# A change to a kernel

A Trainium2 kernel in raw Bass. Each change is traced through the code before it is run; then its result is given, and at the end why.

## The inputs

From the reference program:

~~~python
kernel_name = 'mk_macaron_d1_jaxref_r8_92c561'
_drawn_inputs = setup_inputs
def setup_inputs(seed: int=0):
    np.random.seed(seed)
    _w = jnp.asarray
    def _L0_attn_setup():
        import jax, jax.numpy as jnp
        import numpy as np
        B, L, D_INNER, N_STATE, DT_RANK = (2, 128, 256, 16, 64)
        key = jax.random.key(seed)
        k0, k1, k2, k3 = jax.random.split(key, 4)
        x = jax.random.normal(k0, (B, L, D_INNER), dtype=jnp.float32)
        W_x = jax.random.normal(k1, (DT_RANK + 2 * N_STATE, D_INNER), dtype=jnp.float32) * 0.02
        W_dt = jax.random.uniform(k2, (D_INNER, DT_RANK), minval=-0.1, maxval=0.1, dtype=jnp.float32)
        inv_dt_min = float(np.log(np.expm1(0.001)))
        inv_dt_max = float(np.log(np.expm1(0.1)))
        b_dt = jax.random.uniform(k3, (D_INNER,), minval=inv_dt_min, maxval=inv_dt_max, dtype=jnp.float32)
        A_log = jnp.log(jnp.broadcast_to(jnp.arange(1, N_STATE + 1, dtype=jnp.float32), (D_INNER, N_STATE)))
        D = jnp.ones((D_INNER,), dtype=jnp.float32)
        return {'x': x, 'W_x': W_x, 'W_dt': W_dt, 'b_dt': b_dt, 'A_log': A_log, 'D': D}
    _L0_attn_in = _L0_attn_setup()
    def _L0_ffn_setup():
        import jax, jax.numpy as jnp
        import numpy as np
        SEQ, BS, D, F, E = (128, 2, 256, 256, 8)
        key = jax.random.key(seed)
        ks = jax.random.split(key, 8)
        s = 0.02
        return {'hidden_states': jax.random.normal(ks[0], (SEQ, BS, D), jnp.float32), 'router_w': jax.random.normal(ks[1], (D, E), jnp.float32) * s, 'gate_w': jax.random.normal(ks[2], (E, D, F), jnp.float32) * s, 'up_w': jax.random.normal(ks[3], (E, D, F), jnp.float32) * s, 'down_w': jax.random.normal(ks[4], (E, F, D), jnp.float32) * s, 'shared_gate_w': jax.random.normal(ks[5], (D, F), jnp.float32) * s, 'shared_up_w': jax.random.normal(ks[6], (D, F), jnp.float32) * s, 'shared_down_w': jax.random.normal(ks[7], (F, D), jnp.float32) * s}
    _L0_ffn_in = _L0_ffn_setup()
    _d = {'L0_attn_x': _L0_attn_in['x'], 'L0_attn_W_x': _L0_attn_in['W_x'], 'L0_attn_W_dt': _L0_attn_in['W_dt'], 'L0_attn_b_dt': _L0_attn_in['b_dt'], 'L0_attn_A_log': _L0_attn_in['A_log'], 'L0_attn_D': _L0_attn_in['D'], 'L0_ffn_router_w': _L0_ffn_in['router_w'], 'L0_ffn_gate_w': _L0_ffn_in['gate_w'], 'L0_ffn_up_w': _L0_ffn_in['up_w'], 'L0_ffn_down_w': _L0_ffn_in['down_w'], 'L0_ffn_shared_gate_w': _L0_ffn_in['shared_gate_w'], 'L0_ffn_shared_up_w': _L0_ffn_in['shared_up_w'], 'L0_ffn_shared_down_w': _L0_ffn_in['shared_down_w']}
    _x0 = _d['L0_attn_x']
    _d['L0_attn_x'] = jax.random.normal(jax.random.fold_in(jax.random.key(seed), 1), (4, 512, 256), dtype=_x0.dtype)
    del _x0
    return _d
def setup_inputs(seed=0):
    import zlib
    import numpy as np
    out = dict(_drawn_inputs(seed))
    spreads = {'L0_attn_D': (1.0, 0.2)}
    factors = {'L0_attn_W_x': 4.722,
     'L0_attn_W_dt': 8.0,
     'L0_attn_b_dt': 7.197,
     'L0_attn_A_log': 6.79,
     'L0_ffn_router_w': 8.0,
     'L0_ffn_gate_w': 8.0,
     'L0_ffn_up_w': 8.0,
     'L0_ffn_down_w': 8.0,
     'L0_ffn_shared_gate_w': 4.54,
     'L0_ffn_shared_up_w': 4.483,
     'L0_ffn_shared_down_w': 4.482}
    for name, (base, spread) in spreads.items():
        noise = np.random.default_rng([zlib.crc32(name.encode()), seed]).standard_normal(out[name].shape)
        drawn = base * np.exp(spread * noise) if base else spread * noise
        out[name] = jnp.asarray(drawn.astype(out[name].dtype))
    for name, factor in factors.items():
        out[name] = (out[name] * factor).astype(out[name].dtype)
    return out
~~~

## The kernel

This version passes the check below. Parts that the changes do not touch are left out, as marked.

~~~python
from contextlib import ExitStack
import concourse.bass as bass
from concourse import mybir
ALU = mybir.AluOpType
ACT = mybir.ActivationFunctionType
AX = mybir.AxisListType
F32 = mybir.dt.float32
BF16 = mybir.dt.bfloat16
I32 = mybir.dt.int32
U32 = mybir.dt.uint32
P = 128
LN_EPS = 1e-5
def macaron_kernel(nc, x, w_xT, w_dtT, b_dt, a_log, d_skip, router_w, gate_w, up_w, down_w,
                   sh_gate_w, sh_up_w, sh_down_w, out):
    BATCH, L, D = x.shape
    E, _, F = gate_w.shape
    R = w_dtT.shape[0]
    N = a_log.shape[1]
    KC = D // P
    LT = L // P
    GT = BATCH * LT
    TOK = GT * P
    RUNS = 2
    NR = GT + E - 1
    WIDE = (D + 2, 2 * D + 2)
    XR = 7
    AHEAD = 3
    RING = 4
    TURNS = 3
    STATES = BATCH * N
    BY_DVE = (((2, 2, 2, 1, 1, 2, 2, 2, 0, 0, 0, 1, 0, 1, 0, 1),) + ((1, 1, 2, 1, 1, 2, 2, 2, 0, 0, 0, 1, 0, 1, 0, 1),) * 2
              + ((1, 1, 2, 1, 1, 1, 1, 0, 1, 1, 1, 0, 1, 1, 1, 1),))
# ... lines 33 to 38 stand in the diff
    row_tiles = [t.rearrange("(t p) w -> p t w", p=P) for t in rows]
    rest = nc.dram_tensor("rest", [TOK, D], F32, kind="Internal").ap()
    rest_tiles = rest.rearrange("(t p) d -> p t d", p=P)
    token_out = nc.dram_tensor("token_out", [TOK, D], F32, kind="Internal").ap()
    c_dram = nc.dram_tensor("c_dram", [BATCH, N, L], F32, kind="Internal").ap()
    out_flat = out.rearrange("b l d -> (b l) d")
    token_out_tiles = token_out.rearrange("(t p) d -> p t d", p=P)
    with ExitStack() as ctx:
        def sb(name, shape, dt=F32):
            return ctx.enter_context(nc.sbuf_tensor(name, shape, dt))
        def sem(name):
            return ctx.enter_context(nc.semaphore(name))
        x_sb = sb("x_sb", [P, GT, D])
        xn_no = sb("xn_no", [P, GT, D + 2])
        xnT = sb("xnT", [P, KC, TOK])
# ... lines 54 to 62 stand in the diff
        a_neg = sb("a_neg", [P, KC, N])
        dt_sb = sb("dt_sb", [P, KC, 2 * L])
        dtx_t = sb("dtx_t", [P, 2, LT, D])
        ident = sb("ident", [P, P])
        before = sb("before", [P, P], BF16)
        ones = sb("ones", [P, P], BF16)
        neg_half = sb("neg_half", [P, LT])
# ... lines 70 to 100 left out
        w_exp = sb("w_exp", [P, KC, L])
        tt = sb("tt", [P, 2, 4, P])
        th = sb("th", [P, 2, F])
        q_sb = sb("q_sb", [P, 2, F])
        h_sb = sb("h_sb", [P, 2, F])
        y_sb = sb("y_sb", [P, 4, D])
        da = sb("da", [P, RING, KC, L])
        hs = sb("hs", [P, RING, KC, L])
        dbx_t = sb("dbx_t", [P, TURNS, LT, D])
        gs = sb("gs", [P, 2, KC, L])
        c_sb = sb("c_sb", [P, RING, L])
        xn = xn_no[:, :, 0:D]
        sh_th = hs[:, 0]
        sh_q = hs[:, 1]
        sh_h = gs
        xr = da[:].rearrange("p u k t -> p (u k t)")[:, 0:XR * WIDE[1]].rearrange("p (u w) -> p u w", u=XR)
        of_place = dbx_t[:, 0].rearrange("p i d -> p (i d)").bitcast(BF16).rearrange("p (i q) -> p i q", i=GT)
# ... lines 118 to 124 stand in the diff
        last = dbx_t[:, 1].rearrange("p i d -> p (i d)").rearrange("p (k t) -> p k t", k=KC)
        pair = [ctx.enter_context(nc.psum_tensor(f"bank{2 * i}", [P, 2, 512], F32)) for i in range(4)]
        bank = [pair[i // 2][:, i % 2, :] for i in range(8)]
        H = bank[0:2]
        T, Y = bank[2], bank[3]
        YA = bank[6:8]
        YS = bank[4:6]
        DBX = (pair[0], pair[2])
        YR = (Y, YS[0])
        SEQ = [b[:, 0:2 * NR].rearrange("p (c j) -> p c j", c=2) for b in (YA[0], T)]
        B_T = Y[:, 0:BATCH * LT * N].rearrange("p (b i n) -> p b i n", b=BATCH, i=LT)
# ... lines 136 to 138 left out
        x_in = [sem(f"x_in{b}") for b in range(BATCH)]
        small_in = sem("small_in")
        a_log_in = sem("a_log_in")
        router_in = sem("router_in")
        shared_in = sem("shared_in")
        experts_in = sem("experts_in")
        consts = sem("consts")
        pool_chain = sem("pool_chain")
        dve_chain = sem("dve_chain")
        ln_stats, ln_rstd, ln_xn, ln_tp, ln_xnT = (sem(f"ln_{s}") for s in ("stats", "rstd", "xn", "tp", "xnT"))
        rt_logits, rt_top, rt_exp, rt_onehot, rt_count, rt_read, rt_expert, rt_score, rt_place, rt_seq, rt_ids = (
            sem(f"rt_{s}") for s in ("logits", "top", "exp", "onehot", "count", "read", "expert", "score", "place", "seq",
                                     "ids"))
        sh_gu, sh_tanh, sh_mul, sh_hidden, sh_y, sh_x = (
            sem(f"sh_{s}") for s in ("gu", "tanh", "mul", "hidden", "y", "x"))
        ff_gu, ff_tanh, ff_mul, ff_hidden, ff_tp, ff_tpc, ff_y, ff_yc = (
            sem(f"ff_{s}") for s in ("gu", "tanh", "mul", "hidden", "tp", "tpc", "y", "yc"))
        ff_in = [sem(f"ff_in{u}") for u in range(XR)]
        rest_in = [sem(f"rest_in{u}") for u in range(XR)]
        ff_out = [sem(f"ff_out{u}") for u in range(4)]
        xn_out = sem("xn_out")
        rest_out = sem("rest_out")
        rows_full = sem("rows_full")
        xr_set = sem("xr_set")
        da_zero = sem("da_zero")
# ... lines 164 to 172 stand in the diff
            sem(f"sc_{s}") for s in ("da", "act", "dve", "dbx", "h", "g", "tp", "x"))
        sc_last = sem("sc_last")
        def pj_bank(b, k):
            return YA[k] if b == 0 else T
        def turn_bank(c, q):
            return ((T, Y), (T, H[0] if q < 2 else T), (T, T))[c][q % 2]
        def shared_banks(r, b, fo):
# ... lines 180 to 184 left out
        def states_by(engine, s):
            return sum(engine in (("dve",) if v else ()) + (("act",) if v < LT else ()) for v in sum(BY_DVE, ())[0:s])
        def last_one(s):
            return s == STATES - 1
        def seq(b):
            return slice((b % 2) * L, (b % 2 + 1) * L)
# ... lines 191 to 196 left out
        def _(sp):
            def rows_of(b):
                return slice(b * LT, (b + 1) * LT)
            for b in range(BATCH):
                sp.dma_start(x_sb[:, rows_of(b), :], x_rows[:, rows_of(b), :]).then_inc(x_in[b], 16)
                if b == 0:
                    sp.dma_start(w_rt[:], router_w.rearrange("(k p) e -> p k e", p=P)).then_inc(router_in, 16)
            sp.dma_start(w_gu[:, :, SHARED, 0:F], sh_gate_w.rearrange("(k p) f -> p k f", p=P)).then_inc(shared_in, 16)
            sp.dma_start(w_gu[:, :, SHARED, F:], sh_up_w.rearrange("(k p) f -> p k f", p=P)).then_inc(shared_in, 16)
            sp.dma_start(w_dn[:, :, SHARED, :], sh_down_w.rearrange("(k p) f -> p k f", p=P)).then_inc(shared_in, 16)
            for k in range(KC):
                for w, lo in ((gate_w, 0), (up_w, F)):
                    sp.dma_start(w_gu[:, k, 0:E, lo:lo + F],
# ... lines 210 to 218 stand in the diff
                sp.wait_ge(rt_score, r + 1)
                for b in range(BATCH):
                    sp.dma_start(row_tiles[0][:, rows_of(b), :], xn_no[:, rows_of(b), :]).then_inc(xn_out, 16)
                for b in range(BATCH if r == 1 else 0):
                    sp.dma_start(row_tiles[1][:, rows_of(b), 0:D + 2], xn_no[:, rows_of(b), :]).then_inc(rows_full, 16)
            def rest_rows(b):
                sp.wait_ge(sh_x, GT // 2 + LT // 2 * (b + 1))
                sp.dma_start(rest_tiles[:, rows_of(b), :], x_sb[:, rows_of(b), :]).then_inc(rest_out, 16)
# ... lines 227 to 233 stand in the diff
                if s >= RING:
                    sp.wait_ge(sc_g, s - RING + 1)
                sp.dma_start(c_sb[:, s % RING, :], c_dram[s // N, s % N:s % N + 1, :].to_broadcast([P, L])).then_inc(c_in[s % RING], 16)
            xn_rows(0)
            for u in range(4):
                sp.wait_ge(ff_out[u], 16 * uses(u))
            for b in range(BATCH):
                sp.dma_start(xn[:, rows_of(b), :], token_out_tiles[:, rows_of(b), :]).then_inc(back_in[b], 16)
# ... lines 242 to 249 left out
            for u in range(4):
                sp.wait_ge(ff_out[u], 16 * uses(u) * RUNS)
        @block.gpsimd
        def _(pool):
# ... lines 254 to 258 left out
            nc.gpsimd.memset(ident[:], 0.0)
# ... lines 260 to 265 left out
            nc.gpsimd.iota(tile_no[:], [[1, NR]], base=0, channel_multiplier=0, allow_small_or_imprecise_dtypes=True)
            nc.gpsimd.iota(tile_first[:], [[P, GT]], base=0, channel_multiplier=0, allow_small_or_imprecise_dtypes=True)
            nc.gpsimd.iota(tile_one[:], [[1, GT]], base=1, channel_multiplier=0, allow_small_or_imprecise_dtypes=True)
            nc.gpsimd.iota(col_no[:], [[1, P]], base=0, channel_multiplier=0, allow_small_or_imprecise_dtypes=True)
            link(nc.gpsimd.iota(part_no[:], [[0, 1]], base=0, channel_multiplier=1, allow_small_or_imprecise_dtypes=True))
            nc.gpsimd.affine_select(out=ident[:], in_=ident[:], compare_op=ALU.not_equal, fill=1.0, base=0,
                                    pattern=[[-1, P]], channel_multiplier=1)
# ... lines 273 to 278 stand in the diff
                link(nc.gpsimd.tensor_scalar(var_eps[:, tiles], mv[:, tiles, 1], 1.0, LN_EPS, ALU.mult, ALU.add))
                nc.gpsimd.tensor_tensor(rstd[:, tiles], var_eps[:, tiles], neg_half[:], ALU.pow).then_inc(ln_rstd, 1)
            def normalise(c, b):
                pool.wait_ge(ln_rstd, BATCH * c + b + 1)
                for i in range(LT * b, LT * (b + 1)):
                    nc.gpsimd.tensor_scalar(xn[:, i], x_sb[:, i, :], mv[:, i, 0:1], rstd[:, i:i + 1],
                                            ALU.subtract, ALU.mult).then_inc(ln_xn, 1)
            def experts(r):
                rows_back = (token_out, out_flat)[r]
                def gather(j, lo, hi, source, done):
                    u = j % XR
                    nc.gpsimd.indirect_dma_start(
                        out=xr[:, u, lo:hi], out_offset=None, in_=source,
# ... lines 292 to 301 left out
                if r == 1:
                    pool.wait_ge(rest_out, 16 * BATCH)
                    for j in range(XR):
                        gather(j, WIDE[0], WIDE[1], rest, rest_in)
# ... lines 306 to 317 left out
            def combine(b):
                pool.wait_ge(sh_x, LT // 2 * (b + 1))
                pool.wait_ge(back_in[b], 16)
                tiles = slice(LT * b, LT * (b + 1))
                nc.gpsimd.tensor_tensor(x_sb[:, tiles], xn[:, tiles], x_sb[:, tiles], ALU.add).then_inc(back_x, 1)
            def scan(b):
                for n in range(N):
# ... lines 325 to 331 left out
                    nc.gpsimd.tensor_tensor(gs[:, s % 2], hs[:, s % RING], c_sb[:, s % RING].unsqueeze(1).to_broadcast([P, KC, L]),
# ... lines 333 to 337 left out
                        normalise(1, BATCH - 1)
                    if b > 0 and n == 3:
                        rstd_of(2, b - 1)
                        if b < BATCH - 1:
                            normalise(2, b - 1)
            for b in range(BATCH):
                rstd_of(0, b)
# ... lines 345 to 351 stand in the diff
            for b in range(BATCH - 1):
                rstd_of(1, b)
            normalise(1, BATCH - 2)
            for b in range(BATCH):
                scan(b)
            rstd_of(2, BATCH - 1)
            experts(1)
        @block.scalar
        def _(act):
            def ln_copy(c, q):
                act.wait_ge(ln_tp, (GT // 2) * c + q + 1)
                src = turn_bank(c, q).rearrange("p (i k t) -> p i k t", i=2, k=KC)
                dst = xnT[:, :, 2 * q * P:(2 * q + 2) * P].rearrange("p k (i t) -> p i k t", i=2)
                nc.scalar.activation(dst, src, ACT.Copy).then_inc(ln_xnT, 1)
# ... lines 366 to 368 left out
            def shared_tanh(r, b, fo):
# ... lines 370 to 373 left out
                nc.scalar.activation(sh_th[:, u % 2], shared_banks(r, b, fo)[0], ACT.Tanh, scale=0.5).then_inc(sh_tanh, 1)
            def routed(r):
                def tanh(j):
# ... lines 377 to 379 left out
                    nc.scalar.activation(th[:, j % 2], H[j % 2][:, 0:F], ACT.Tanh, scale=xr[:, j % XR, D:D + 1]).then_inc(ff_tanh, 1)
                def copy(j, lo=0, hi=4):
                    act.wait_ge(ff_tp, (NR + 2) * r + j + 2)
                    nc.scalar.activation(tt[:, (j + 1) % 2, lo:hi], T[:, lo * P:hi * P].rearrange("p (a t) -> p a t", t=P),
                                         ACT.Copy).then_inc(ff_tpc, 1)
                copy(-1, lo=2)
                for j in range(NR):
                    tanh(j)
                    copy(j, lo=2 if j == 0 else 0, hi=2 if j == NR - 1 else 4)
                copy(NR, hi=2)
            def route(r):
                act.wait_ge(rt_top, r + 1)
                nc.scalar.activation(score[:, 0], top[:], ACT.Exp, scale=-1.0).then_inc(rt_exp, 1)
            def project_copy(b):
                act.wait_ge(pj_all, b + 1)
# ... lines 395 to 415 stand in the diff
                for k in range(KC):
                    nc.scalar.activation(da[:, s % RING, k, 1:L], dt_sb[:, k, seq(s // N)][:, 1:L], ACT.Exp,
                                         scale=a_neg[:, k, s % N:s % N + 1]).then_inc(sc_da, 1)
            def outer(s):
                b, n = divmod(s, N)
                mine = LT - BY_DVE[b][n]
                if mine == 0:
# ... lines 423 to 425 left out
                act.wait_ge(pj_btc, b + 1)
                act.wait_ge(pj_dtx, 2 * b + (mine + 1) // 2)
                for i in range(mine):
                    step = nc.scalar.activation(dbx_t[:, s % TURNS, i, :], dtx_t[:, b % 2, i, :], ACT.Copy, scale=b_t[:, b, i, n:n + 1])
                step.then_inc(sc_act, 1)
            def ahead(s):
                if s % N == 0:
                    act.wait_ge(pj_dt, KC * (s // N + 1))
                decay(s)
                outer(s)
            def scan(b):
                more = b + 1 < BATCH
                for n in range(N):
                    if N * b + n + AHEAD < STATES:
                        ahead(N * b + n + AHEAD)
                    if b == 1 and n == 0:
# ... lines 442 to 453 stand in the diff
                    if b == 0 and n == 15:
                        ln_copy(1, 6)
                    turn = 13 if more else 10
                    if b > 0 and n in (turn, turn + 1):
                        ln_copy(2, 2 * (b - 1) + n - turn)
            for b in range(BATCH):
# ... lines 460 to 463 left out
                    shared_tanh(0, b, fo)
            routed(0)
            act.wait_ge(a_log_in, 16)
            nc.scalar.activation(a_exp[:], a_in[:], ACT.Exp).then_inc(a_ready, 1)
            act.wait_ge(a_ready, 1)
            nc.scalar.activation(a_neg[:], a_exp[:], ACT.Copy, scale=-1.0).then_inc(a_ready, 1)
# ... lines 470 to 479 stand in the diff
            ln_copies(1, 1)
            act.wait_ge(a_ready, 2)
            ahead(0)
            ln_copy(1, 4)
            for s in range(1, AHEAD):
                ahead(s)
# ... lines 486 to 499 left out
        def _(pe):
            def ln_transposes(c, q):
                pe.wait_ge(ln_xn, GT * c + 2 * q + 2)
                if c == 2:
                    pe.wait_ge(ln_xnT, (GT // 2) * c + q)
                    pe.wait_ge(pj_dtx, 2 * min(q // 2 + 3, BATCH))
                elif c == 1:
                    if q == 0:
                        pe.wait_ge(sh_hidden, 6)
                    if q == 6:
                        pe.wait_ge(pj_copy, 3)
                    if q >= 2:
                        pe.wait_ge(ln_xnT, GT // 2 + q)
                elif q >= 2:
                    pe.wait_ge(ln_xnT, q - 1)
                dst = turn_bank(c, q)
                for i in range(2):
                    for k in range(KC):
                        last = nc.tensor.transpose(dst[:, (i * KC + k) * P:(i * KC + k + 1) * P],
                                                   xn[:, 2 * q + i, k * P:(k + 1) * P], ident[:])
# ... lines 520 to 523 left out
            def route(r, b):
# ... lines 525 to 528 left out
                for i in range(LT * b, LT * (b + 1)):
                    for k in range(KC):
                        last = nc.tensor.matmul(LG[r][:, i, :], xnT[:, k, i * P:(i + 1) * P], w_rt[:, k, :],
# ... lines 532 to 545 left out
            def shared_down(r, b, halves=(0, 1)):
# ... lines 547 to 551 left out
                if (r, b) == (0, 3):
                    pe.wait_ge(pj_dtx, 2)
                elif (r, b) == (1, 0):
                    pe.wait_ge(sc_x, KC * BATCH)
                for q in (2 * b + h for h in halves):
                    if q >= 2 and (r, b) != (0, 3):
                        pe.wait_ge(sh_x, (GT // 2) * r + q - 1)
                    for i in range(2):
                        for k in range(KC):
                            t = (2 * q + i) % LT
                            last = nc.tensor.matmul(shared_out(r, q)[:, i * D:(i + 1) * D], hidden_rows(r, b)[:, k, t * P:(t + 1) * P],
                                                    w_dn[:, k, SHARED, :], start=(k == 0), stop=(k == KC - 1))
                    last.then_inc(sh_y, 1)
            def shared_gate_up(r, b, fo):
                if (r, b, fo) == (0, 3, 1):
                    pe.wait_ge(sh_x, 6)
                elif (r, b) == (1, 0):
                    pe.wait_ge(sc_h, STATES - 1 + fo)
                elif b > 0:
# ... lines 571 to 577 left out
                for w, dst in zip((0, F), shared_banks(r, b, fo)):
                    for k in range(KC):
                        last = nc.tensor.matmul(dst, w_gu[:, k, SHARED, w + fo * P:w + (fo + 1) * P],
                                                xnT[:, k, b * L:(b + 1) * L], start=(k == 0), stop=(k == KC - 1))
                last.then_inc(sh_gu, 1)
            def routed(r):
# ... lines 584 to 592 left out
                def turn(j):
                    if j >= 0:
                        pe.wait_ge(ff_tpc, (NR + 2) * r + j + 1)
                    if j >= 1:
                        pe.wait_ge(ff_hidden, NR * r + j)
                        for k in range(KC):
                            last = nc.tensor.transpose(T[:, k * P:(k + 1) * P], h_sb[:, (j - 1) % 2, k * P:(k + 1) * P], ident[:])
                    if j + 1 < NR:
                        u = (j + 1) % XR
                        pe.wait_ge(ff_in[u], 16 * (xr_uses(u) * r + (j + 1) // XR + 1))
                        for k in range(KC):
                            last = nc.tensor.transpose(T[:, (2 + k) * P:(3 + k) * P], xr[:, u, k * P:(k + 1) * P], ident[:])
                    last.then_inc(ff_tp, 1)
                def down(j):
# ... lines 607 to 610 left out
                    elif j == 1:
                        pe.wait_ge(sh_x, (4, GT)[r])
                    for k in range(KC):
                        last = nc.tensor.matmul(YR[j % 2][:, 0:D], tt[:, j % 2, k], w_dn[:, k, bass.ds(e, 1), :].squeeze(1),
# ... lines 615 to 626 left out
                turn(NR)
                down(NR - 2)
                down(NR - 1)
            def project(b):
                lo = b * L
                pe.wait_ge(ln_xnT, GT // 2 + 2 * b + 2)
                if b > 0:
# ... lines 634 to 640 stand in the diff
                if b == 0:
                    pe.wait_ge(sh_hidden, 6)
# ... lines 643 to 649 stand in the diff
                if b > 0 and k > 0:
# ... lines 651 to 657 stand in the diff
                    pe.wait_ge(pj_dtx, 2 * b + h)
                dst = YA[h] if b == 0 else T
                for i in range(2):
                    for k in range(KC):
                        lo = (b % 2) * L + (2 * h + i) * P
                        mm = nc.tensor.transpose(dst[:, (i * KC + k) * P:(i * KC + k + 1) * P], dt_sb[:, k, lo:lo + P], ident[:])
                mm.then_inc(pj_tp, 1)
            def turn_dbx(s):
                if s >= 2:
                    pe.wait_ge(sc_h, s - 1)
                elif s == 0:
# ... lines 669 to 673 left out
                for k in range(KC):
                    for i in range(LT):
                        mm = nc.tensor.transpose(DBX[s % 2][:, k, i * P:(i + 1) * P], dbx_t[:, s % TURNS, i, k * P:(k + 1) * P], ident[:])
                mm.then_inc(sc_dbx, 1)
            def add(s):
                if s == 0:
                    pe.wait_ge(sh_x, GT // 2)
                elif s % N == 0:
# ... lines 682 to 684 left out
                for k in range(KC):
# ... lines 686 to 688 left out
                    for i in range(LT):
                        mm = nc.tensor.matmul(YA[k][:, i * P:(i + 1) * P], products[:, k, i * P:(i + 1) * P], ident[:],
                                              start=(s % N == 0 and i == 0), stop=(s % N == N - 1), is_transpose=True, skip_group_check=True)
                mm.then_inc(sc_tp, 1)
            def skip(b):
                lo = b * L
                if b == 0:
                    pe.wait_ge(consts, 1 + KC)
                for k in range(KC):
                    for i in range(LT):
                        nc.tensor.matmul(YA[k][:, i * P:(i + 1) * P], xnT[:, k, lo + i * P:lo + (i + 1) * P], d_diag[:, k, :],
                                         start=False, stop=False, skip_group_check=True)
            def scan(b):
                more = b + 1 < BATCH
                for n in range(N):
                    s = N * b + n
                    if more and n == 4:
                        project_bt(b + 1)
                    if not more and n in ROUTES:
                        route(1, ROUTES.index(n))
                    if s + 2 < STATES:
                        turn_dbx(s + 2)
                    if s == 0:
                        shared_down(0, 3, (1,))
                        ln_transposes(1, 5)
                        project(1)
                    if last_one(s):
# ... lines 716 to 728 stand in the diff
                    if (b, n) in ((0, 13), (1, N - 1)):
                        project(b + 2)
                    if b == 0 and n in (14, 15):
                        ln_transposes(1, n - 8)
            pe.wait_ge(consts, 1)
            for _ in range(14):
                nc.tensor.matmul(YA[1][:, 0:P], ident[:], ident[:], start=True, stop=True)
# ... lines 736 to 745 left out
            shared_gate_up(0, 0, 1)
            shared_gate_up(0, 1, 0)
            shared_down(0, 0)
            sequence(0)
            shared_gate_up(0, 1, 1)
            shared_down(0, 1)
            routed(0)
# ... lines 753 to 759 stand in the diff
                project_z(0, k)
            project_bt(0)
            for fo in range(KC):
                shared_gate_up(0, 3, fo)
            ln_transposes(1, 2)
            for h in range(2):
                turn_dt(0, h)
# ... lines 767 to 773 left out
            add(STATES - 1)
# ... lines 775 to 793 left out
        def _(dve):
# ... lines 795 to 806 left out
            def normalise(c, b):
                dve.wait_ge(ln_stats, BATCH * c + b + 1)
                dve.wait_ge(ln_rstd, BATCH * c + b + 1)
                for i in range(LT * b, LT * (b + 1)):
                    nc.vector.tensor_scalar(xn[:, i], x_sb[:, i, :], mv[:, i, 0:1], rstd[:, i:i + 1],
                                            ALU.subtract, ALU.mult).then_inc(ln_xn, 1)
            def shared_hidden(r, b, fo):
# ... lines 814 to 816 left out
                nc.vector.scalar_tensor_tensor(out=sh_q[:, fo], in0=sh_th[:, fo], scalar=1.0, in1=gate,
                                               op0=ALU.add, op1=ALU.mult).then_inc(sh_mul, 1)
                dve.wait_ge(sh_mul, u + 1)
                nc.vector.tensor_tensor(hidden_rows(r, b)[:, fo], sh_q[:, fo], up, ALU.mult).then_inc(sh_hidden, 1)
            def route(r):
# ... lines 822 to 835 left out
                link(nc.vector.tensor_scalar(score[:, 1], score[:, 0], 1.0, None, ALU.add))
                link(nc.vector.reciprocal(score[:, 2], score[:, 1]))
                nc.vector.tensor_scalar(xn_no[:, :, D], score[:, 2], 0.5, None, ALU.mult)
                nc.vector.scalar_tensor_tensor(out=xn_no[:, :, D + 1], in0=score[:, 2], scalar=0.25, in1=score[:, 2],
# ... lines 840 to 845 left out
                link(nc.vector.tensor_tensor_scan(upto[:].rearrange(flat), keep[:].rearrange(flat),
                                                  COUNT.rearrange(flat), 0.0, ALU.mult, ALU.add))
                nc.vector.tensor_tensor(slot_m[:, 0], upto[:], COUNT, ALU.subtract)
                link(nc.vector.tensor_tensor(over[:], upto[:, :, GT - 1:GT].to_broadcast([P, E, GT]),
                                             tile_first[:].unsqueeze(1).to_broadcast([P, E, GT]), ALU.is_gt))
                nc.vector.tensor_tensor(slot_m[:, 1], slot_m[:, 0], RANK, ALU.add).then_inc(rt_read, 1)
                link(nc.vector.tensor_reduce(n_tiles[:], over[:], AX.X, ALU.add))
                link(nc.vector.tensor_tensor_scan(tiles_upto[:], ones_e[:], n_tiles[:], 0.0, ALU.mult, ALU.add))
                link(nc.vector.tensor_tensor(start_e[:, 0], tiles_upto[:], n_tiles[:], ALU.subtract))
                link(nc.vector.tensor_scalar(start_e[:, 1], start_e[:, 0], float(P), None, ALU.mult))
                link(nc.vector.tensor_tensor(slot_m[:, 2], slot_m[:, 1], start_e[:, 1].unsqueeze(2).to_broadcast([P, E, GT]), ALU.add))
                link(nc.vector.tensor_tensor(slot_m[:, 3], slot_m[:, 2], onehot[:], ALU.mult))
                link(nc.vector.tensor_reduce(slot_f[:], slot_m[:, 3].rearrange("p e i -> p i e"), AX.X, ALU.add))
                shared_hidden(*((0, 0, 1), (1, 2, 0))[r])
                link(nc.vector.tensor_scalar(place[:, 0], slot_f[:], 1.0 / P, -(P / 2 - 0.5) / P, ALU.mult, ALU.add))
                link(nc.vector.tensor_scalar(place[:, 1], place[:, 0], 1.5 * 2.0 ** 23, -1.5 * 2.0 ** 23, ALU.add, ALU.add))
                link(nc.vector.scalar_tensor_tensor(out=place[:, 2], in0=place[:, 1], scalar=-float(P), in1=slot_f[:],
                                                    op0=ALU.mult, op1=ALU.add))
# ... lines 864 to 867 left out
                for half in range(2):
                    some = slice(half * GT // 2, (half + 1) * GT // 2)
# ... lines 870 to 874 left out
                link(nc.vector.tensor_reduce(expert_f[:], past, AX.X, ALU.add))
                nc.vector.tensor_scalar(expert[:], expert_f[:], float(E - 1), None, ALU.min).then_inc(rt_expert, 1)
            def row_ids(r):
                dve.wait_ge(rt_seq, r + 1)
                link(nc.vector.tensor_scalar(row_f[:, 0], SEQ[r][:, 0], float(P), -float(P), ALU.mult, ALU.add))
                link(nc.vector.tensor_tensor(row_f[:, 1], row_f[:, 0], SEQ[r][:, 1], ALU.add))
                link(nc.vector.tensor_scalar(row_f[:, 0], row_f[:, 1], 0.0, float(2 * TOK), ALU.is_lt, ALU.mult))
                nc.vector.tensor_tensor(row_token[:], row_f[:, 1], row_f[:, 0], ALU.add).then_inc(rt_ids, 1)
            def shared_result(r, b, halves=(0, 1)):
                for q in (2 * b + h for h in halves):
                    dve.wait_ge(sh_y, (GT // 2) * r + q + 1)
                    rows = x_sb[:, 2 * q:2 * q + 2]
                    nc.vector.scalar_tensor_tensor(out=rows, in0=shared_out(r, q).rearrange("p (i d) -> p i d", i=2), scalar=0.25,
                                                   in1=rows, op0=ALU.mult, op1=ALU.add).then_inc(sh_x, 1)
            def routed(r):
                def hidden(j):
                    u = j % 2
                    dve.wait_ge(ff_tanh, NR * r + j + 1)
                    nc.vector.scalar_tensor_tensor(out=q_sb[:, u], in0=th[:, u], scalar=1.0, in1=H[u][:, 0:F],
                                                   op0=ALU.add, op1=ALU.mult).then_inc(ff_mul, 1)
# ... lines 895 to 898 left out
                def result(j):
# ... lines 900 to 905 left out
                    if r == 0:
                        nc.vector.tensor_scalar(y_sb[:, u], YR[j % 2][:, 0:D], xr[:, j % XR, D + 1:D + 2], None,
                                                ALU.mult).then_inc(ff_yc, 1)
                    else:
                        nc.vector.scalar_tensor_tensor(out=y_sb[:, u], in0=YR[j % 2][:, 0:D], scalar=xr[:, j % XR, D + 1:D + 2],
                                                       in1=xr[:, j % XR, D + 2:], op0=ALU.mult, op1=ALU.add).then_inc(ff_yc, 1)
# ... lines 912 to 917 left out
            def combine(b):
                dve.wait_ge(sh_x, LT // 2 * (b + 1))
                dve.wait_ge(back_in[b], 16)
                tiles = slice(LT * b, LT * (b + 1))
                nc.vector.tensor_tensor(x_sb[:, tiles], xn[:, tiles], x_sb[:, tiles], ALU.add).then_inc(back_x, 1)
            def project_bt(b):
# ... lines 924 to 943 stand in the diff
                nc.vector.tensor_tensor(dtx_t[:, b % 2, 2 * h:2 * h + 2, :], src, xn[:, LT * b + 2 * h:LT * b + 2 * h + 2, :],
                                        ALU.mult).then_inc(pj_dtx, 1)
            def outer(s):
                b, n = divmod(s, N)
                mine = BY_DVE[b][n]
                if mine == 0:
# ... lines 950 to 952 left out
                if n == 0:
                    dve.wait_ge(pj_dtx, 2 * (b + 1))
                if b == BATCH - 1:
                    dve.wait_ge(rt_logits, BATCH + sum(p + 3 <= n for p in ROUTES))
                nc.vector.tensor_tensor(dbx_t[:, s % TURNS, LT - mine:, :], dtx_t[:, b % 2, LT - mine:, :],
                                        B_T[:, b, LT - mine:, n:n + 1].to_broadcast([P, mine, D]), ALU.mult).then_inc(sc_dve, 1)
            def scan(b):
                more = b + 1 < BATCH
                for n in range(N):
# ... lines 962 to 971 left out
                    nc.vector.tensor_tensor_scan(hs[:, s % RING].rearrange(flat), da[:, s % RING].rearrange(flat),
                                                 DBX[s % 2][:, :, :].rearrange(flat), 0.0, ALU.mult, ALU.add).then_inc(sc_h, 1)
# ... lines 974 to 978 left out
                    if not more and n == 5:
                        normalise(2, b - 1)
                    if b > 0 and n == 1:
                        add_y(b - 1)
                    if b > 0 and n == 2:
                        dve.wait_ge(sc_x, KC * b)
# ... lines 985 to 994 stand in the diff
                dve.wait_ge(sc_h, STATES)
                dve.wait_ge(c_in[(STATES - 1) % RING], 16 * ((STATES - 1) // RING + 1))
                dve.wait_ge(sc_dbx, STATES)
                for k in range(KC):
                    nc.vector.tensor_tensor(last[:, k], hs[:, (STATES - 1) % RING, k], c_sb[:, (STATES - 1) % RING],
                                            ALU.mult).then_inc(sc_last, 1)
            def add_y(b):
                dve.wait_ge(sc_tp, N * (b + 1))
                for k in range(KC):
                    rows = x_sb[:, b * LT:(b + 1) * LT, k * P:(k + 1) * P]
                    nc.vector.tensor_tensor(rows, rows, YA[k].rearrange("p (i d) -> p i d", i=LT), ALU.add).then_inc(sc_x, 1)
# ... lines 1006 to 1010 left out
            normalise(0, BATCH - 1)
            dve.wait_ge(consts, 1)
            route(0)
            shared_hidden(0, 1, 0)
            row_ids(0)
            shared_result(0, 0)
# ... lines 1017 to 1023 stand in the diff
            dve.wait_ge(back_x, 1)
            stats_of(1, 0)
            combine(1)
            normalise(1, 0)
            dve.wait_ge(back_x, 2)
            stats_of(1, 1)
# ... lines 1030 to 1035 left out
            for k in range(KC):
                project_w(0, k)
            for k in range(KC):
                project_dt(0, k)
# ... lines 1040 to 1064 left out
_NAMES = ['x', 'W_x', 'W_dt', 'b_dt', 'A_log', 'D', 'router_w', 'gate_w', 'up_w', 'down_w',
          'shared_gate_w', 'shared_up_w', 'shared_down_w']
def kernel(**inputs):
# ... lines 1068 to 1072 left out
    for name in _NAMES:
# ... lines 1074 to 1077 left out
        if name in ("b_dt", "D"):
# ... lines 1079 to 1087 left out
~~~

## The check

Each version is built for the chip and then run in the instruction-level simulator with its race detector on. The run must end, and the outputs must be finite and agree with the reference within bounds. A version can fail by a data race, a semaphore race, a deadlock, NaN or inf, wrong values, a read of memory that it has not written, or a refusal by the build. The simulator fills memory that was never written with NaN and refuses most reads of bytes that still belong to an earlier tile.

## Change 1, to the kernel above

~~~diff
--- before.py
+++ after.py
@@ -33,6 +33,8 @@
     ROUTES = (4, 8, 13)
     DRAINS = (10, 16, 19)
     SHARED = E
+    B_ROW, C_ROW = P - 2 * N, P - N
+    assert R + 1 <= B_ROW
     assert D == F == KC * P and L == 512 and GT == 16 and E == 8 and NR == 23 and N == 16
     x_rows = x.rearrange("b l d -> (b l) d").rearrange("(t p) d -> p t d", p=P)
     rows = [nc.dram_tensor(f"rows{r}", [TOK, WIDE[r]], F32, kind="Internal").ap() for r in range(RUNS)]
@@ -54,9 +56,8 @@
         w_gu = sb("w_gu", [P, KC, E + 1, 2 * F])
         w_dn = sb("w_dn", [P, KC, E + 1, D])
         w_rt = sb("w_rt", [P, KC, E])
-        w_x = sb("w_x", [P, KC, R + 2 * N])
-        w_dt = sb("w_dt", [R, D])
-        b_sb = sb("b_sb", [P, KC])
+        w_x = sb("w_x", [P, KC, P])
+        w_dt = sb("w_dt", [R + 1, D])
         d_sb = sb("d_sb", [P, KC])
         a_in = sb("a_in", [P, KC, N])
         a_exp = sb("a_exp", [P, KC, N])
@@ -118,7 +119,7 @@
         here = dbx_t[:, 2].rearrange("p i d -> p (i d)")[:, 0:GT * NR].rearrange("p (i j) -> p i j", i=GT)
         ids = dbx_t[:, 1].rearrange("p i d -> p (i d)").bitcast(BF16)[:, 0:GT * 2 * NR].rearrange("p (i c j) -> p i c j", i=GT, c=2)
         log_w = tt[:].rearrange("p u a t -> p u (a t)")
-        proj = th[0:R + 2 * N].rearrange("p u f -> p (u f)")
+        proj = th[:].rearrange("p u f -> p (u f)")
         d_diag = q_sb[:, 0].rearrange("p (k t) -> p k t", k=KC)
         b_t = h_sb[:, 0].rearrange("p (b i n) -> p b i n", b=BATCH, i=LT)
         sg_h = y_sb[:].rearrange("p a d -> p (a d)").rearrange("p (k t) -> p k t", k=KC)
@@ -164,9 +165,9 @@
         back_in = [sem(f"back_in{b}") for b in range(BATCH)]
         back_x = sem("back_x")
         a_ready = sem("a_ready")
-        pj_all, pj_copy, pj_bt, pj_btc, pj_z, pj_abs, pj_max, pj_exp, pj_w, pj_rest, pj_ln, pj_sum, pj_dt, pj_tp, pj_dtx = (
-            sem(f"pj_{s}") for s in ("all", "copy", "bt", "btc", "z", "abs", "max", "exp", "w", "rest", "ln", "sum", "dt", "tp",
-                                     "dtx"))
+        pj_all, pj_copy, pj_bt, pj_btc, pj_z, pj_abs, pj_exp, pj_u, pj_rest, pj_max, pj_ln, pj_dt, pj_tp, pj_dtx = (
+            sem(f"pj_{s}") for s in ("all", "copy", "bt", "btc", "z", "abs", "exp", "u", "rest", "max", "ln", "dt", "tp", "dtx"))
+        w_pad = sem("w_pad")
         c_rows = sem("c_rows")
         c_in = [sem(f"c_in{u}") for u in range(RING)]
         sc_da, sc_act, sc_dve, sc_dbx, sc_h, sc_g, sc_tp, sc_x = (
@@ -210,9 +211,12 @@
                                  w[:, k * P:(k + 1) * P, :].rearrange("e p f -> p e f")).then_inc(experts_in, 16)
                 sp.dma_start(w_dn[:, k, 0:E, :],
                              down_w[:, k * P:(k + 1) * P, :].rearrange("e p f -> p e f")).then_inc(experts_in, 16)
-            sp.dma_start(w_x[:], w_xT.rearrange("(k p) r -> p k r", p=P)).then_inc(small_in, 16)
-            sp.dma_start(w_dt[:], w_dtT).then_inc(small_in, 16)
-            sp.dma_start(b_sb[:], b_dt).then_inc(small_in, 16)
+            w_x_rows = w_xT.rearrange("(k p) r -> p k r", p=P)
+            sp.dma_start(w_x[:, :, 0:R], w_x_rows[:, :, 0:R]).then_inc(small_in, 16)
+            sp.dma_start(w_x[:, :, B_ROW:], w_x_rows[:, :, R:]).then_inc(small_in, 16)
+            sp.dma_start(w_dt[0:R, :], w_dtT).then_inc(small_in, 16)
+            sp.dma_start(w_dt[R:R + 1, :].rearrange("o (k p) -> o k p", k=KC),
+                         b_dt.rearrange("p (o k) -> o k p", o=1), allow_slow_non_contiguous=True).then_inc(small_in, 16)
             sp.dma_start(d_sb[:], d_skip).then_inc(small_in, 16)
             sp.dma_start(a_in[:], a_log.rearrange("(k p) n -> p k n", p=P)).then_inc(a_log_in, 16)
             def xn_rows(r):
@@ -227,7 +231,7 @@
                 sp.dma_start(row_tiles[1][:, rows_of(b), D + 2:], x_sb[:, rows_of(b), :]).then_inc(rows_full, 16)
             def rows_out(b):
                 sp.wait_ge(pj_copy, b + 1)
-                sp.dma_start(c_dram[b], proj[R + N:]).then_inc(c_rows, 16)
+                sp.dma_start(c_dram[b], proj[C_ROW:]).then_inc(c_rows, 16)
             def c_load(s):
                 if s % N == 0:
                     sp.wait_ge(c_rows, 16 * (s // N + 1))
@@ -273,6 +277,7 @@
             nc.gpsimd.affine_select(out=before[:], in_=before[:], compare_op=ALU.is_gt, fill=0.0, base=0,
                                     pattern=[[1, P]], channel_multiplier=-1)
             nc.gpsimd.memset(keep[:, :, 0:1], 0.0).then_inc(consts, 1)
+            nc.gpsimd.memset(w_x[:, :, R:B_ROW], 0.0).then_inc(w_pad, 1)
             def rstd_of(c, b):
                 tiles = slice(b * LT, (b + 1) * LT)
                 pool.wait_ge(ln_stats, BATCH * c + b + 1)
@@ -345,7 +350,7 @@
             nc.gpsimd.memset(xr, 0.0).then_inc(xr_set, 1)
             experts(0)
             nc.gpsimd.memset(da[:, :, :, 0:1], 0.0).then_inc(da_zero, 1)
-            pool.wait_ge(small_in, 16 * 4)
+            pool.wait_ge(small_in, 16 * 5)
             pool.wait_ge(consts, 1)
             for k in range(KC):
                 nc.gpsimd.tensor_scalar(d_diag[:, k, :], ident[:], d_sb[:, k:k + 1], None, ALU.mult).then_inc(consts, 1)
@@ -395,21 +400,23 @@
                 if b > 0:
                     act.wait_ge(c_rows, 16 * b)
                     act.wait_ge(pj_bt, b)
-                nc.scalar.activation(proj, pj_bank(b, 0)[0:R + 2 * N, :], ACT.Copy).then_inc(pj_copy, 1)
+                nc.scalar.activation(proj, pj_bank(b, 0), ACT.Identity, bias=ident[:, R:R + 1]).then_inc(pj_copy, 1)
             def project_abs(b, k):
                 act.wait_ge(pj_z, KC * b + k + 1)
                 if b > 0:
-                    act.wait_ge(pj_rest, KC * b)
-                nc.scalar.activation(w_exp[:, k], pj_bank(b, k), ACT.Abs, bias=b_sb[:, k:k + 1]).then_inc(pj_abs, 1)
-                nc.scalar.activation(dt_sb[:, k, seq(b)], pj_bank(b, k), ACT.Relu, bias=b_sb[:, k:k + 1]).then_inc(pj_max, 1)
-            def project_exp(b):
-                act.wait_ge(pj_abs, KC * (b + 1))
-                nc.scalar.activation(w_exp[:], w_exp[:], ACT.Exp, scale=-1.0).then_inc(pj_exp, 1)
+                    act.wait_ge(pj_rest, KC * (b - 1) + k + 1)
+                nc.scalar.activation(w_exp[:, k], pj_bank(b, k), ACT.Abs).then_inc(pj_abs, 1)
+                act.wait_ge(pj_abs, KC * b + k + 1)
+                nc.scalar.activation(w_exp[:, k], w_exp[:, k], ACT.Exp, scale=-1.0).then_inc(pj_exp, 1)
+            def project_u(b, k):
+                act.wait_ge(pj_exp, KC * b + k + 1)
+                nc.scalar.activation(dt_sb[:, k, seq(b)], w_exp[:, k], ACT.Copy, bias=1.0).then_inc(pj_u, 1)
             def project_ln(b):
-                act.wait_ge(pj_exp, b + 1)
+                act.wait_ge(pj_exp, KC * (b + 1))
                 if b > 0:
-                    act.wait_ge(pj_sum, KC * b)
-                nc.scalar.activation(log_w, w_exp[:], ACT.Ln, bias=1.0).then_inc(pj_ln, 1)
+                    act.wait_ge(pj_dt, KC * b)
+                for k in (range(KC) if b == 0 else (slice(0, KC),)):
+                    nc.scalar.activation(log_w[:, k], w_exp[:, k], ACT.Ln, bias=1.0).then_inc(pj_ln, 1)
             def decay(s):
                 if s >= RING:
                     act.wait_ge(sc_h, s - RING + 1)
@@ -442,12 +449,11 @@
                         ln_copy(1, 7)
                     if more and b != 1 and n == 0:
                         project_copy(b + 1)
-                    late = int(b == 0)
-                    if more and n in (1 + late, 2 + late):
-                        project_abs(b + 1, n - 1 - late)
-                    if more and n == 3 + late:
-                        project_exp(b + 1)
-                    if more and n == 4 + late:
+                    for k in range(KC):
+                        if more and n == ((1, 5), (2, 5))[b == 0][k]:
+                            project_abs(b + 1, k)
+                            project_u(b + 1, k)
+                    if more and n == 6:
                         project_ln(b + 1)
                     if b == 0 and n == 14:
                         project_copy(2)
@@ -470,10 +476,10 @@
             for fo in range(KC):
                 shared_tanh(0, 2, fo)
             ln_copies(1, 0)
+            act.wait_ge(consts, 1)
             project_copy(0)
             for k in range(KC):
                 project_abs(0, k)
-            project_exp(0)
             project_ln(0)
             for fo in range(KC):
                 shared_tanh(0, 3, fo)
@@ -634,7 +640,7 @@
                     pe.wait_ge(ln_xnT, (GT // 2 + 6, GT // 2 + 6, GT + 2)[b - 1])
                     pe.wait_ge(pj_dtx, 2 * b)
                 for k in range(KC):
-                    mm = nc.tensor.matmul(pj_bank(b, 0)[0:R + 2 * N, :], w_x[:, k, :], xnT[:, k, lo:lo + L], start=(k == 0), stop=(k == KC - 1))
+                    mm = nc.tensor.matmul(pj_bank(b, 0), w_x[:, k, :], xnT[:, k, lo:lo + L], start=(k == 0), stop=(k == KC - 1))
                 mm.then_inc(pj_all, 1)
             def project_bt(b):
                 pe.wait_ge(pj_copy, b + 1)
@@ -643,7 +649,7 @@
                 else:
                     pe.wait_ge(sc_dve, states_by("dve", N * (b - 1) + 4 + 3))
                 for i in range(LT):
-                    mm = nc.tensor.transpose(B_T[:, b, i, :], proj[R:R + N, i * P:(i + 1) * P], ident[R:R + N, R:R + N])
+                    mm = nc.tensor.transpose(B_T[:, b, i, :], proj[B_ROW:C_ROW, i * P:(i + 1) * P], ident[B_ROW:C_ROW, B_ROW:C_ROW])
                 mm.then_inc(pj_bt, 1)
             def project_z(b, k):
                 pe.wait_ge(pj_copy, b + 1)
@@ -651,7 +657,7 @@
                     pe.wait_ge(pj_max, KC * b + k)
                 if (b, k) == (2, 0):
                     pe.wait_ge(ln_xnT, GT)
-                nc.tensor.matmul(pj_bank(b, k), w_dt[:, k * P:(k + 1) * P], proj[0:R], start=True, stop=True).then_inc(pj_z, 1)
+                nc.tensor.matmul(pj_bank(b, k), w_dt[:, k * P:(k + 1) * P], proj[0:R + 1], start=True, stop=True).then_inc(pj_z, 1)
             def turn_dt(b, h):
                 pe.wait_ge(pj_dt, KC * (b + 1))
                 if b > 0 and h > 0:
@@ -716,13 +722,13 @@
                         shared_gate_up(1, 0, 0)
                     if s > 0:
                         add(s - 1)
-                    late = int(b == 0)
-                    if more and n in (late, late + 1):
-                        project_z(b + 1, n - late)
+                    for k in range(KC):
+                        if more and n == ((0, 4), (1, 4))[b == 0][k]:
+                            project_z(b + 1, k)
                     if n == 3:
                         skip(b)
-                    if more and n in (8, 10):
-                        turn_dt(b + 1, (n - 8) // 2)
+                    if more and n in (9, 11):
+                        turn_dt(b + 1, (n - 9) // 2)
                     turn = 12 if more else 9
                     if b > 0 and n in (turn, turn + 1):
                         ln_transposes(2, 2 * (b - 1) + n - turn)
@@ -753,7 +759,8 @@
             for fo in range(KC):
                 shared_gate_up(0, 2, fo)
             shared_down(0, 2)
-            pe.wait_ge(small_in, 16 * 4)
+            pe.wait_ge(small_in, 16 * 5)
+            pe.wait_ge(w_pad, 1)
             ln_batch(1, 0)
             project(0)
             for k in range(KC):
@@ -924,20 +931,21 @@
                 dve.wait_ge(pj_bt, b + 1)
                 nc.vector.tensor_copy(b_t[:, b], B_T[:, b]).then_inc(pj_btc, 1)
             def project_w(b, k):
-                if k == 0:
-                    dve.wait_ge(pj_exp, b + 1)
-                    dve.wait_ge(pj_max, KC * (b + 1))
-                elif b > 0:
-                    dve.wait_ge(pj_dt, KC * b + 1)
-                nc.vector.tensor_scalar(pj_bank(b, k), w_exp[:, k], 1.0, -1.0, ALU.add, ALU.add).then_inc(pj_w, 1)
-                dve.wait_ge(pj_w, KC * b + k + 1)
-                nc.vector.tensor_tensor(pj_bank(b, k), w_exp[:, k], pj_bank(b, k), ALU.subtract).then_inc(pj_rest, 1)
+                dt = dt_sb[:, k, seq(b)]
+                if b == 0:
+                    dve.wait_ge(pj_exp, k + 1)
+                    nc.vector.tensor_scalar(dt, w_exp[:, k], 1.0, None, ALU.add).then_inc(pj_u, 1)
+                dve.wait_ge(pj_u, KC * b + k + 1)
+                nc.vector.scalar_tensor_tensor(out=dt, in0=dt, scalar=-1.0, in1=w_exp[:, k],
+                                               op0=ALU.add, op1=ALU.subtract).then_inc(pj_rest, 1)
+                dve.wait_ge(pj_rest, KC * b + k + 1)
+                nc.vector.scalar_tensor_tensor(out=dt, in0=pj_bank(b, k), scalar=0.0, in1=dt,
+                                               op0=ALU.max, op1=ALU.subtract).then_inc(pj_max, 1)
             def project_dt(b, k):
-                dve.wait_ge(pj_ln, b + 1)
-                dve.wait_ge(pj_rest, KC * b + k + 1)
-                nc.vector.tensor_tensor(pj_bank(b, k), log_w[:, k], pj_bank(b, k), ALU.add).then_inc(pj_sum, 1)
-                dve.wait_ge(pj_sum, KC * b + k + 1)
-                nc.vector.tensor_tensor(dt_sb[:, k, seq(b)], pj_bank(b, k), dt_sb[:, k, seq(b)], ALU.add).then_inc(pj_dt, 1)
+                dve.wait_ge(pj_max, KC * b + (k + 1 if b == 0 else KC))
+                dve.wait_ge(pj_ln, k + 1 if b == 0 else KC + b)
+                nc.vector.tensor_tensor(dt_sb[:, k, seq(b)], log_w[:, k], dt_sb[:, k, seq(b)],
+                                        ALU.add).then_inc(pj_dt, 1 if b == 0 else KC)
             def project_dtx(b, h):
                 dve.wait_ge(pj_tp, 2 * b + h + 1)
                 src = (YA[h] if b == 0 else T).rearrange("p (i d) -> p i d", i=2)
@@ -985,10 +993,10 @@
                         stats_of(2, b - 1)
                     if more and n == 4:
                         project_bt(b + 1)
-                    if more and n in (5, 7):
-                        project_w(b + 1, (n - 5) // 2)
-                    if more and n in (6, 8):
-                        project_dt(b + 1, (n - 6) // 2)
+                    if more and n in (3, 6):
+                        project_w(b + 1, (n - 3) // 3)
+                    if more and n == 8:
+                        project_dt(b + 1, slice(0, KC))
                     if more and n in (10, 12):
                         project_dtx(b + 1, (n - 10) // 2)
             def last_product():
@@ -1017,7 +1025,7 @@
             shared_hidden(0, 1, 1)
             shared_result(0, 1)
             routed(0)
-            dve.wait_ge(small_in, 16 * 4)
+            dve.wait_ge(small_in, 16 * 5)
             for fo in range(KC):
                 shared_hidden(0, 2, fo)
             combine(0)
~~~

### Trace

1. The diff, in order.
 - Constants: B_ROW = 128 - 32 = 96 and C_ROW = 112; the assert is 65 <= 96.
 - Buffers: `w_x` widens to 128 columns, `w_dt` grows to 65 rows, `b_sb` goes. `proj` becomes all of `th`, [128, 512].
 - Semaphores: `pj_w` and `pj_sum` go, `pj_u` and `w_pad` come; `pj_max` moves from ACT to DVE.
 - SP: `w_x` by two DMAs, `b_dt` into row 64 of `w_dt`; `c_dram` from `proj[112:]`.
 - Pool: memset of `w_x[:, :, 64:96]`; `small_in` waits become 80.
 - ACT: `project_copy` adds a bias, `project_abs` includes Exp, `project_u` is new, Ln is split for b = 0; turns move.
 - PE: 128-row projection, B transposes at partition 96, K = 65 for z; turns move.
 - DVE: `project_w` and `project_dt` work in `dt_sb` instead of PSUM; turns move.

2. Are all operands of the projection written? Columns 0:64 and 96:128 come by DMA, 64:96 by the memset, which increments `w_pad`. PE has `pe.wait_ge(small_in, 16 * 5)` and `pe.wait_ge(w_pad, 1)` before `project(0)`. The `small_in` DMAs are two for `w_x`, two for `w_dt` and one for `d_sb`: five, 80. `w_dt` rows 0:64 and row 64 are disjoint and all written.

3. Is the bias row right? `b_sb[:]`, [128, 2], was loaded from `b_dt` directly, and was used as column k for channels k*128+p. "p (o k) -> o k p" gives [1, 2, 128], matching row 64 seen as "o (k p)". So w_dt[64, k*128+p] = b_dt[p, k]. The slow element-wise source is flagged by `allow_slow_non_contiguous=True`; whether the builder knows that name is not visible.

4. Is the row of ones right? Projection row 64 is zero, since column 64 of `w_x` is zero. `ACT.Identity, bias=ident[:, R:R + 1]` adds 1 at partition 64 only. ACT now has `act.wait_ge(consts, 1)` before `project_copy(0)`, the same wait under which PE reads `ident`. z then contracts 65 rows of both operands and includes the bias, so the Abs and the max need none.

5. Is the B transpose legal at partition 96? It uses `proj[96:112]` and `ident[96:112, 96:112]`. The Trainium skill's TensorE page allows operand starts at 0/32/64/96. B sits in projection rows 96..111 and C in 112..127, so `rows_out` takes the right 16 rows. A narrower builder check remains a residual risk.

6. Arithmetic, with w = exp(-|z|): dt = 1+w; then (dt - 1) - w; then max(z,0) - that, which is max(z,0) + (w - ((1+w)-1)); then + ln(1+w). This equals the old Relu plus the old rest plus the log. The max instruction has one PSUM input, which is legal.

7. Same-engine hazards. The DVE page says program order does not make a read after write safe, so each step needs a wait. The u step is followed by `dve.wait_ge(pj_u, KC * b + k + 1)`, rest by the `pj_rest` wait, max by the `pj_max` wait in `project_dt`. On ACT, Abs to in-place Exp waits on `pj_abs`; `project_u` and Ln wait on `pj_exp`. All are closed.

8. Can `pj_u`, with two incrementing engines, be met by the wrong one? DVE makes 1 and 2 for b = 0. ACT makes 3 only after `pj_z` 3, which needs `pj_copy` 2, hence `pj_all` 2 and `project(1)`, which has `pe.wait_ge(pj_dtx, 2 * b)`. `pj_dtx` 2 comes after the DVE waits for b = 0. The order holds.

9. `pj_dt` counts: b = 0 gives 1, 2; each later batch gives +2 once, so 4, 6, 8. `decay` and `turn_dt` wait for KC*(b+1). Only the full value is awaited. The skill overview speaks of compute semaphores incrementing by 1, so +2 is a small builder risk. `pj_ln`: 1, 2 at b = 0, then 3, 4, 5; the wait is KC + b = 3, 4, 5.

10. Reuse of `w_exp` and `log_w`. For b = 1, k = 0, Abs overwrites after `pj_rest` >= 1, the last DVE read of `w_exp[:, 0]`. For b = 3, k = 1 it needs 6, which is batch 2's second rest. Ln is an earlier reader on ACT itself; DVE waits for `pj_ln` before `pj_dtx`, `project(b)` waits for `pj_dtx`, and `project_copy(b)`, ahead of the Abs, waits for `pj_all`. `log_w` is overwritten after `pj_dt` KC*b.

11. Reuse of `dt_sb`: `project_u(2, 0)` writes half 0 in scan(1). Decays of batch 0 are issued on ACT up to scan(0), n = 12, and `decay(20)`, ahead of that write at scan(1), n = 1, waits for `sc_h` 17, whose DVE scans waited for `sc_da` of all of batch 0; PE's `turn_dt(0, h)` and DVE's dtx precede `pj_dtx` 4, which `project(2)` awaited. Closed.

12. Bank T for b > 0. z(b,0) is read by ACT Abs, then by the DVE max, which waited on `pj_u` and so on Abs. z(b,1) waits `pj_max` KC*b+1, the last reader, so no collision arises. `turn_dt` follows `pj_dt`, after both max steps. `project(b+2)` in T waits for `pj_dtx`. For b = 0 the two z use YA[0] and YA[1], and `turn_dt(0, h)` waits for `pj_dt` 2.

13. Do the moved turns deadlock? For scan(0): PE z(1,0) n=1, ACT n=2, DVE n=3, PE z(1,1) n=4, ACT n=5, DVE n=6, ACT Ln n=6, DVE dt n=8, PE turn n=9, DVE dtx n=10, PE turn n=11, DVE dtx n=12. PE at n=4 needs scan 4 for `turn_dbx(6)`; DVE reaches it after n=3, which needs ACT n=2 and, of PE's turns, none after n=1. DVE n=6 needs ACT n=5, whose `decay(8)` needs `sc_h` 5. PE n=9 needs scan 9 for `turn_dbx(11)`, whose dbx was turned at PE n=7. No edge points back. Scan(1) and scan(2) differ only by z at n=0 and Abs at n=1; `project_copy(2)` is at n=14 of scan(0) and `project_copy(3)` at n=0 of scan(2), ahead of them. `ln_transposes(2, 0)` at n=12 needs `pj_dtx` 6, from DVE n=12, which needs PE n=11 only.

14. Reuse of `proj`: the next copy waits for `c_rows` and `pj_bt`, and its z reads preceded `pj_z` waits on ACT. The added partitions 96 to 127 share the whole-tile users of `th`; their own readers, the B transposes and the DMA to `c_dram`, are the ones that the `pj_bt` and `c_rows` waits cover.

15. Weighing: no fault was found. The riskiest access is T's second z over the first, closed by `pe.wait_ge(pj_max, KC * b + k)` with `pj_max` now on the last reader. What remains is refusal by the builder: partition 96, the +2 increment or the DMA flag. The forecast is a pass.

Verdict before the run: it passes the check (chance of passing: 77 in 100).

### Result

The version passed the check. It also gave the right result on a Trainium2 chip.

## Why change 1 passed

A near version failed with a data race:

~~~text
RaceCondition: Serialization hazard (Pool instruction with Q7 core 4 writing SBUF partitions 64-79 then Pool instruction with Q7 core 0 writing SBUF partitions 64-79): the earlier instruction is Pool instruction #22 and engine Pool is only synchronized with Pool instructions through #17 when the current instruction issues; two Q7 cores both reading, or both writing, the same 16 SBUF partitions at the same time can corrupt data and hang the Pool engine (seen on trn2 hardware). Make the Pool engine wait for the earlier instruction's completion before it issues the current one.
Earlier instruction:
I-267 :  PL Memset out=[dt.float32@one_row_set:[[1, 128], [1, 1]]] mode=Const constant=0 
[cut]
~~~

From that version to this one:

~~~diff
--- before.py
+++ after.py
@@ -59,5 +59,4 @@
         w_x = sb("w_x", [P, KC, P])
         w_dt = sb("w_dt", [R + 1, D])
-        one_row = sb("one_row", [P, 1])
         d_sb = sb("d_sb", [P, KC])
         a_in = sb("a_in", [P, KC, N])
@@ -279,7 +278,5 @@
                                     pattern=[[1, P]], channel_multiplier=-1)
             nc.gpsimd.memset(keep[:, :, 0:1], 0.0).then_inc(consts, 1)
-            nc.gpsimd.memset(w_x[:, :, R:B_ROW], 0.0)
-            nc.gpsimd.memset(one_row[:], 0.0)
-            nc.gpsimd.memset(one_row[R:R + 1, :], 1.0).then_inc(w_pad, 1)
+            nc.gpsimd.memset(w_x[:, :, R:B_ROW], 0.0).then_inc(w_pad, 1)
             def rstd_of(c, b):
                 tiles = slice(b * LT, (b + 1) * LT)
@@ -404,5 +401,5 @@
                     act.wait_ge(c_rows, 16 * b)
                     act.wait_ge(pj_bt, b)
-                nc.scalar.activation(proj, pj_bank(b, 0), ACT.Identity, bias=one_row[:]).then_inc(pj_copy, 1)
+                nc.scalar.activation(proj, pj_bank(b, 0), ACT.Identity, bias=ident[:, R:R + 1]).then_inc(pj_copy, 1)
             def project_abs(b, k):
                 act.wait_ge(pj_z, KC * b + k + 1)
@@ -480,5 +477,5 @@
                 shared_tanh(0, 2, fo)
             ln_copies(1, 0)
-            act.wait_ge(w_pad, 1)
+            act.wait_ge(consts, 1)
             project_copy(0)
             for k in range(KC):
~~~

The easiest place to break was the row of ones. It needs 1.0 at partition 64 and 0 elsewhere, as a bias operand. This version takes it from the identity: `ACT.Identity, bias=ident[:, R:R + 1]`, under `act.wait_ge(consts, 1)`. `affine_select` puts 1.0 on the diagonal, so column 64 is that vector and Pool writes nothing new for it.

The near version built it with `memset(one_row[:], 0.0)` and then `memset(one_row[R:R + 1, :], 1.0)`, with no wait between. The message names the first as the earlier instruction, I-267, whose core 4 writes partitions 64-79. The later one is cut off. It is likely the memset starting at partition 64, where core 0 covers 64-79. Pool was synchronized only through #17, and the earlier instruction is #22.

The deciding rule comes from the message: two Q7 cores must not both write the same 16 partitions without a wait. The GPSIMD page says consecutive Pool instructions are no barrier between cores, and warns there of stale reads.

The one memset left, `w_x[:, :, R:B_ROW]`, starts at partition 0, as does its neighbour on `keep`. Each core therefore stays on its own partitions.

The trace in hindsight. The forecast was right. Step 4 decided it: it found the 1 at partition 64 and the `consts` wait. No step put the added `w_x` memset beside its Pool neighbours, so the hazard that the near version met was not examined.

Step 13 is false in "which needs PE n=11 only": the DVE turn n=12 of scan(1) also runs the scan of state 28, which reads `da` written by ACT's decay at n=9. The conclusion stands, because that decay is earlier. Step 9 puts a `pj_dt` wait in `decay`; it stands in `ahead`, which calls `decay`, so its order holds.

The recounted values 80, `pj_dt` 4, 6, 8 and `pj_ln` 3, 4, 5 hold. Step 14 closed partitions 96 to 127 on their users and waits. The result settles the doubts on partition 96, the +2 increment and `allow_slow_non_contiguous`.

To carry over. When a change adds Pool memsets, compare their start partitions with those of the earlier Pool writes that Pool has not waited for or drained: a full-tile write followed by one starting at another partition puts two Q7 cores on the same 16 partitions unless Pool waits or drains between them.
